# A change to a kernel

A Trainium2 kernel in raw Bass. Each change is traced through the code before it is run; then its result is given, and at the end why.

## The inputs

From the reference program:

~~~python
kernel_name = 'mk_flamingo_gated_d2_seqx_r4_70f2af'
~~~

The reference program's inputs, by name, type and shape:

~~~text
x: float32 [4, 512, 256]
ctx_1024: float32 [4, 64, 256]
mask_1x1xSxS2_ik0: int32 [1, 1, 512, 64]
g_xattn: float32 [2]
g_ffn: float32 [2]
L0_xattn_Wq: float32 [256, 256]
L0_xattn_Wk: float32 [256, 256]
L0_xattn_Wv: float32 [256, 256]
L0_xattn_Wo: float32 [256, 256]
L0_ffn_Wr: float32 [256, 8]
L0_ffn_br: float32 [8]
L0_ffn_W1: float32 [8, 256, 1024]
L0_ffn_b1: float32 [8, 1024]
L0_ffn_W2: float32 [8, 1024, 512]
L0_ffn_b2: float32 [8, 512]
L0_ffn_W3: float32 [8, 512, 256]
L0_ffn_b3: float32 [8, 256]
L1_xattn_Wq_w: float32 [256, 256]
L1_xattn_Wq_b: float32 [256]
L1_xattn_Wk_w: float32 [256, 256]
L1_xattn_Wk_b: float32 [256]
L1_xattn_Wv_w: float32 [256, 256]
L1_xattn_Wv_b: float32 [256]
L1_xattn_Wo_w: float32 [256, 256]
L1_xattn_Wo_b: float32 [256]
L1_ffn_gate_w: float32 [2, 256]
L1_ffn_w1: float32 [2, 256, 1024]
L1_ffn_b1: float32 [2, 1024]
L1_ffn_w2: float32 [2, 1024, 256]
L1_ffn_b2: float32 [2, 256]
L1_ffn_sw1: float32 [256, 1024]
L1_ffn_sb1: float32 [1024]
L1_ffn_sw2: float32 [1024, 256]
L1_ffn_sb2: float32 [256]
~~~

## The kernel

This version passes the check below. Parts that the changes do not touch are left out, as marked.

~~~python
import numpy as np
from contextlib import ExitStack
import concourse.bass as bass
from concourse import mybir
F32 = mybir.dt.float32
F32R = mybir.dt.float32r
BF16 = mybir.dt.bfloat16
I32 = mybir.dt.int32
ALU = mybir.AluOpType
ACT = mybir.ActivationFunctionType
AX = mybir.AxisListType
B, S, D = 4, 512, 256
# ... lines 13 to 15 left out
P = 128
T = B * S
NT = T // P
# ... lines 19 to 22 left out
E0, F1, F2 = 8, 1024, 512
E1, FH = 2, 1024
M1, M2, MH = F1 // P, F2 // P, FH // P
SLOT = 256
HALVES = SLOT // P
SLOTS0 = T // SLOT + E0 - 1
# ... lines 29 to 34 left out
BITS = 4
HIDDEN_BANKS = (2, 3, 6, 7)
# ... lines 37 to 44 left out
def normalise(nc, pool, mv, half, tmp, rstd, shift, step, count):
    def link(ins):
# ... lines 47 to 49 left out
        pool.wait_ge(step, count)
    link(nc.gpsimd.tensor_scalar(half, mv[:, :, 1], EPS, -0.5, ALU.add, ALU.mult))
    for _ in range(3):
# ... lines 53 to 58 left out
def normalise_on_vector(nc, dve, mv, var, tmp, rstd, shift, step, q):
    count = 7 * q
    def link(ins):
# ... lines 62 to 64 left out
        dve.wait_ge(step, count)
# ... lines 66 to 89 left out
def sigmoid_attention(nc, k, io):
# ... lines 91 to 93 left out
    LAST = len(NORMS) - 1
# ... lines 95 to 97 left out
    with ctx:
        def sb(name, shape, dt=F32):
            return ctx.enter_context(nc.sbuf_tensor(f"a_{name}", shape, dt))
# ... lines 101 to 122 left out
        warm = sb("warm", [P, 1])
# ... lines 124 to 129 left out
        wh_ok, wl_ok, kp_done, kT_ok, odd_ok, kzh_ok, kzl_ok = (
            sem(n) for n in ("wh_ok", "wl_ok", "kp_done", "kT_ok", "odd_ok", "kzh_ok", "kzl_ok"))
# ... lines 132 to 150 left out
        ps = k["ps"]
        block = ctx.enter_context(nc.Block(no_gpsimd_drain=True))
        @block.sync
        def _(sp):
# ... lines 155 to 179 left out
        def _(pool):
# ... lines 181 to 222 left out
            for q in range(1, LAST):
# ... lines 224 to 232 left out
                else:
# ... lines 234 to 237 left out
                    if b == 1:
# ... lines 239 to 242 left out
                        pool.dma_start(ex, k["xs0"][bass.ds(e * T, SLOT), :].rearrange("(t p) d -> p t d", p=P)).then_inc(ex_ld, 16)
# ... lines 244 to 246 left out
            pool.sem_inc(early.rows_out, 1)
            scatter(B - 2)
        @block.scalar
        def _(act):
            def input_hi(b):
                act.wait_ge(t1_done, b + 1)
                nc.scalar.activation(k["xT_hi"][:, b % 2], ps[:, 0:2, :], ACT.Copy).then_inc(th1_ok, 1)
            def q_hi(b):
# ... lines 255 to 257 left out
                nc.scalar.activation(qT_hi[:, b % 2], ps[:, 2:4, :], ACT.Copy).then_inc(qh_ok, 1)
# ... lines 259 to 265 left out
            def output_hi(b, c):
# ... lines 267 to 269 left out
                nc.scalar.activation(oT_hi[:, c], ps[:, 6 + c, :], ACT.Copy).then_inc(oh_ok, 1)
            act.wait_ge(i_ok, 5)
            flat = kz_hi[:].rearrange("p c b r a n -> p (c b r a n)").rearrange("p (a n) -> p a n", n=P)
            nc.scalar.activation(flat, k["ident"][:, None, :].to_broadcast([P, KZ // P, P]), ACT.Copy, scale=0.0).then_inc(kz0, 1)
            act.wait_ge(k["ctx_ld"], 16)
            nc.scalar.activation(ctx_hi[:], ctx_raw[:, :, :, None, :].to_broadcast([P, C, B, 2, KEYS]), ACT.Copy).then_inc(ctxh_ok, 1)
            act.wait_ge(wk_ld, 16)
            def weights_hi(w):
                nc.scalar.activation(w_hi[:, w], w_raw[:, w], ACT.Copy).then_inc(wh_ok, 1)
# ... lines 279 to 295 left out
            nc.scalar.activation(kT[:].rearrange("p c b n -> p c (b n)"), ps[:, 4:6, 0:B * KEYS], ACT.Copy).then_inc(kT_ok, 1)
            act.wait_ge(odd_ok, 1)
            act.wait_ge(kT_ok, 1)
            act.wait_ge(kz0, KZ_FILLS)
            def spread(j):
                for a in range(2):
                    r = slice(2 * HD * j, 2 * HD * (j + 1))
                    nc.scalar.activation(kz_hi[r, :, :, j, a, :].rearrange("p c b n -> p (c b) n"),
                                         kT[r].rearrange("p c b n -> p (c b) n"), ACT.Copy, scale=odd[r, a:a + 1]).then_inc(kzh_ok, 1)
# ... lines 305 to 309 left out
            for s in range(B + 1):
# ... lines 311 to 327 left out
                if s >= 1:
# ... lines 329 to 331 left out
                    nc.scalar.activation(xrT[:], ps[:, 0:2, :], ACT.Copy).then_inc(th2_ok, 1)
                if s < B:
                    output_hi(s, 1)
                if s == B - 1:
                    act.wait_ge(et_done, 1)
                    nc.scalar.activation(early.rows, ps[:, 5, :].rearrange("p (c n) -> p c n", c=C), ACT.Copy).then_inc(et_ok, 1)
# ... lines 338 to 342 left out
        def _(dve):
# ... lines 344 to 400 left out
            def place(b, bank):
# ... lines 402 to 486 left out
        def _(pe):
# ... lines 488 to 600 left out
            pe.wait_ge(kT_ok, 1)
# ... lines 602 to 639 left out
class EarlySlot:
# ... lines 641 to 643 left out
    def __init__(self, nc, k, sb):
# ... lines 645 to 648 left out
        self.nc, self.ps = nc, k["ps"]
        self.w1, self.w2, self.w3 = sb("w1_raw", [P, M1, C, P]), sb("w2_raw", [P, M2, M1, P]), sb("w3_raw", [P, M2, D])
        self.star, self.be = sb("star", [1, 1], I32), sb("star_be", [P, M1 + M2])
# ... lines 652 to 654 left out
        self.rows, self.h2 = k["xn"][:, HALVES:HALVES + C], k["xn"][:, TB:TB + M2]
        self.w1_ld, self.w2_ld, self.w3_ld, self.b_ld = (sem(n) for n in ("ew1_ld", "ew2_ld", "ew3_ld", "eb_ld"))
        self.done, self.gelu_ok, self.y_done, self.y_st = (sem(n) for n in ("eh_done", "eg_ok", "ey_done", "ey_st"))
        self.rows_out = sem("rows_out")
    def load(self, sp, io):
        e = sp.value_load(self.star[0:1, 0:1], min_val=0, max_val=E0 - 1)
        sp.dma_start(self.w1[:], io["W1"][bass.ds(e * P, P)]).then_inc(self.w1_ld, 16)
        sp.dma_start(self.be[:], io["b12"][:, bass.ds(e * (M1 + M2), M1 + M2)]).then_inc(self.b_ld, 16)
        sp.dma_start(self.w2[:], io["W2"][bass.ds(e * P, P)]).then_inc(self.w2_ld, 16)
        sp.dma_start(self.w3[:], io["W3"][bass.ds(e * P, P)]).then_inc(self.w3_ld, 16)
# ... lines 665 to 686 left out
    def third_layer(self, pe, parts):
        pe.wait_ge(self.w3_ld, 16)
        for j in parts:
            pe.wait_ge(self.gelu_ok, M1 + j + 1)
            for t in range(HALVES):
                last = self.nc.tensor.matmul(self.result(t), self.h2[:, j, t * P:(t + 1) * P], self.w3[:, j],
                                             start=j == 0, stop=j == M2 - 1)
                if j == M2 - 1:
                    last.then_inc(self.y_done, 1)
    def gelu(self, act, chunks):
        for m in chunks:
# ... lines 698 to 702 left out
            self.nc.scalar.activation(self.hidden(m), self.bank(m), ACT.Gelu, bias=self.be[:, m:m + 1]).then_inc(self.gelu_ok, 1)
class Head:
    AHEAD = 2
    NORMS = 2 * B
    def __init__(self, nc, k, sb, stack):
        def sem(name):
            return stack.enter_context(nc.semaphore(f"h_{name}"))
# ... lines 710 to 721 left out
    def gather(self, pool, b):
        for t in range(b * TB, (b + 1) * TB):
            pool.indirect_dma_start(out=self.k["xn"][:, t, :], out_offset=None, in_=self.k["ys0"],
                                    in_offset=bass.IndirectOffsetOnAxis(ap=self.k["back0"][:, t:t + 1], axis=0)).then_inc(self.yg_ok[b], 16)
# ... lines 726 to 741 left out
    def norm_chain(self, dve, q):
# ... lines 743 to 746 left out
        nc.vector.tensor_scalar(self.rstd[:, q].bitcast(I32), self.var[:].bitcast(I32), -0.5, float(RSQRT_SEED),
# ... lines 748 to 757 left out
def softmax_attention(nc, k, io):
# ... lines 759 to 768 left out
    with ctx:
        def sb(name, shape, dt=F32):
            return ctx.enter_context(nc.sbuf_tensor(f"s_{name}", shape, dt))
        def sem(name):
            return ctx.enter_context(nc.semaphore(f"s_{name}"))
# ... lines 774 to 782 left out
        mask_i, cap = sb("mask_i", [P, TB, KEYS], I32), sb("cap", [P, TB, KEYS])
# ... lines 784 to 803 left out
        ps = k["ps"]
# ... lines 805 to 809 left out
        def _(sp):
# ... lines 811 to 819 left out
            sp.wait_ge(s_done, NT // 2)
            for h in range(2):
                sp.dma_start(f32(sw2_lo(h)), k["fw"][1, E1, :, h * FH:(h + 1) * FH]).then_inc(f2_ld[h], 16)
        @block.gpsimd
        def _(pool):
            nc.gpsimd.memset(bo[:], 0.0).then_inc(bo0, 1)
# ... lines 826 to 832 stand in the diff
            pool.wait_ge(yg_ok[2], 16 * TB)
            head.gather(pool, 3)
            for n in range(NT + 1):
                if n < NT:
                    pool.wait_ge(mx_ok, n + 1)
                    nc.gpsimd.tensor_tensor(sc[:, n % 3], sc[:, n % 3], top[:, n % 2, :, None].to_broadcast([P, HEADS, KEYS]),
# ... lines 839 to 852 left out
        def _(act):
# ... lines 854 to 864 left out
            def transposed_hi(b, done, ok):
                act.wait_ge(done, b + 1)
                nc.scalar.activation(k["xT_hi"][:, :, b * S:(b + 1) * S], ps[:, 0:2, :], ACT.Copy).then_inc(ok, 1)
# ... lines 868 to 883 left out
            nc.scalar.activation(w_hi[:, WO], w_raw[:, 2 + WO], ACT.Copy).then_inc(wh_ok, 1)
# ... lines 885 to 887 left out
            for h in range(2):
                act.wait_ge(f1_ld[h], 16)
                nc.scalar.activation(sw1_hi(h), f32(sw1_lo(h)), ACT.Copy).then_inc(f1h_ok, 1)
            for n in range(TICKS):
# ... lines 892 to 897 left out
                if r == 3 and 0 <= b - 1 < B:
# ... lines 899 to 901 left out
                    nc.scalar.activation(oT_hi[:], ps[:, 2:4, :], ACT.Copy).then_inc(oh_ok, 1)
                if n in ROWS_AT:
                    transposed_hi(ROWS_AT[n], t2_done, th2_ok)
                if 2 <= n < NT + 2:
# ... lines 906 to 909 left out
                    nc.scalar.activation(pT[:, :, i * P:(i + 1) * P], ps[:, 4:6, :].rearrange("p a (j q) -> p (a j) q", q=P),
                                         ACT.Copy).then_inc(pc_ok, 1)
# ... lines 912 to 917 left out
                if n == NT:
                    act.wait_ge(s_done, NT)
                    for h in range(2):
                        act.wait_ge(f2_ld[h], 16)
                        nc.scalar.activation(sw2_hi(h), f32(sw2_lo(h)), ACT.Copy).then_inc(f2h_ok, 1)
# ... lines 923 to 925 left out
        def _(dve):
# ... lines 927 to 1042 left out
        def _(pe):
# ... lines 1044 to 1195 left out
def routing_steps(nc, k, L, sb, sem):
    E = E1 if L else E0
    lg, pos, meta, xs = (k[f"{n}{L}"] for n in ("lg", "pos", "meta", "xs"))
# ... lines 1199 to 1203 left out
    if L:
        spare = k["lg0"][:].rearrange("p t e -> p (t e)").rearrange("p (n e t) -> p n e t", e=E, t=NT)
        tot, inside, upto = (spare[:, i] for i in range(3))
        place = spare[:, 3].rearrange("p e t -> p (e t)").rearrange("p (t e) -> p t e", e=E)
    else:
        tot, inside, upto = (sb(n, [P, E, NT])[:] for n in ("tot", "inside", "upto"))
        place = sb("place", [P, NT, E])[:]
# ... lines 1211 to 1217 left out
    word = sb("word", [P, E])
    posf = top
    chain_s, consts, oh_ok, pre_ok, pos_ok, scat, meta_ok = (
        sem(n) for n in ("r_chain", "consts", "oh_ok", "pre_ok", "pos_ok", "scat", "meta_ok"))
    if L:
        exp_step = sem("exp_step")
    ps = k["ps"]
    def on_pool(pool, meanwhile):
        for e in range(E):
            nc.gpsimd.memset(rank[:, e:e + 1], float(E - e)).then_inc(consts, 1)
        for j in range(T // SLOT):
            nc.gpsimd.memset(step[:, j:j + 1], float(j * SLOT)).then_inc(consts, 1)
        nc.gpsimd.memset(ones[:], 1.0).then_inc(consts, 1)
        nc.gpsimd.memset(ends[:, 0:1], 0.0).then_inc(consts, 1)
        nc.gpsimd.memset(seen[:, 0:1], 0.0).then_inc(consts, 1)
        nc.gpsimd.memset(meta[:], 0).then_inc(consts, 1)
        nc.gpsimd.memset(inside, 1.0).then_inc(consts, 1)
        pool.wait_ge(consts, E + T // SLOT + 5)
        nc.gpsimd.memset(inside[:, :, 0:1], 0.0).then_inc(consts, 1)
        meanwhile()
        pool.wait_ge(pos_ok, 1)
        for t in range(NT):
            pool.indirect_dma_start(out=xs, out_offset=bass.IndirectOffsetOnAxis(ap=pos[:, t:t + 1], axis=0),
# ... lines 1241 to 1246 left out
    def on_dve(dve, between=lambda step: None):
# ... lines 1248 to 1258 left out
        dve.wait_ge(consts, E + T // SLOT + 6)
# ... lines 1260 to 1277 left out
        link(nc.vector.scalar_tensor_tensor(out=word[:], in0=ends[:, 1:E + 1], scalar=float(1 << BITS), in1=ends[:, 0:E],
                                            op0=ALU.mult, op1=ALU.add))
        link(nc.vector.scalar_tensor_tensor(out=word[:], in0=seen[:, 0:E], scalar=float(1 << 2 * BITS), in1=word[:],
                                            op0=ALU.mult, op1=ALU.add))
        nc.vector.tensor_copy(meta[0:1, 0:E], word[0:1, :]).then_inc(meta_ok, 1)
# ... lines 1283 to 1287 left out
        link(nc.vector.tensor_tensor(place, ps[:, 0, 0:NT * E].rearrange("p (t e) -> p t e", e=E),
                                     tot.rearrange("p e t -> p t e"), ALU.add))
        link(nc.vector.tensor_tensor(place, place, oh[:], ALU.mult))
        link(nc.vector.tensor_reduce(posf[:], place, AX.X, ALU.add))
# ... lines 1292 to 1298 left out
def slots_of(nc, eng, meta, e, most):
    word = eng.value_load(meta[0:1, bass.ds(e, 1)], min_val=0, max_val=(((E0 << BITS) + most) << BITS) + most)
    why = "the table is built with these bounds"
    n0 = nc.s_assert_within(eng.snap(word & ((1 << BITS) - 1)), 0, most - 1, skip_runtime_bounds_check_because=why)
    n1 = nc.s_assert_within(eng.snap((word >> BITS) & ((1 << BITS) - 1)), 0, most, skip_runtime_bounds_check_because=why)
    v = nc.s_assert_within(eng.snap(word >> 2 * BITS), 0, E0, skip_runtime_bounds_check_because=why)
    return n0, n1, v
def experts_phase(nc, k, io):
    BL = M1 + M2
    UNIT_BITS = (E0 * T // P).bit_length() - 1
    ctx = ExitStack()
    with ctx:
        def sb(name, shape, dt=F32):
            return ctx.enter_context(nc.sbuf_tensor(f"e_{name}", shape, dt))
# ... lines 1313 to 1319 left out
        w3_hi, w3_lo = (sb(n, [P, M2, D], F32R) for n in ("w3_hi", "w3_lo"))
        w2_hi, w2_lo = (k[n][:].rearrange("p b c n -> p (b c n)").rearrange("p (m j n) -> p m j n", m=M2, j=M1) for n in ("kz_hi", "kz_lo"))
# ... lines 1322 to 1327 left out
        RING = len(HIDDEN_BANKS)
# ... lines 1329 to 1331 left out
        warm = sb("warm", [P, 2])
        be, be_next = sb("be", [P, BL]), sb("be_next", [P, BL])
# ... lines 1334 to 1336 left out
        h32 = sb("h32", [P, RING, SLOT])
        h_hi, h_lo = sb("h_hi", [P, BL, SLOT], F32R), sb("h_lo", [P, BL, SLOT], F32R)
        yo = k["xn"][:, 0:HALVES]
        b_ld, w1_ld, w3_ld, xg_ld = (sem(n) for n in ("b_ld", "w1_ld", "w3_ld", "xg_ld"))
        y_st = k["y0_st"]
# ... lines 1342 to 1344 left out
        ps, meta, xs, ys = k["ps"], k["meta0"], k["xs0"], k["ys0"]
        LAST, UNITS, BLOCKS = B - 1, T // SLOT, T // P
# ... lines 1347 to 1349 left out
        step, over = sb("r_step", [P, BLOCKS]), sb("r_over", [P, E0, BLOCKS])
        slots, some, ends, seen, ones, word = (sb(n, [P, w]) for n, w in (
            ("r_slots", E0), ("r_some", E0), ("r_ends", E0 + 1), ("r_prior", E0 + 1), ("r_ones", E0), ("r_word", E0)))
        spare, count = sb("r_spare", [P, E0]), sb("r_count", [P, SLOTS0 + 1])
        past, rowf = sb("r_past", [P, SLOTS0 + 1, E0]), sb("r_rowf", [P, SLOTS0 + 1])
        rows = sb("r_rows", [1, SLOTS0 + 1], I32)
        skip, visit, visit_ok = sb("r_skip", [P, SLOTS0 + 1, E0]), sb("r_visit", [1, SLOTS0 + 1], I32), sem("visit_ok")
        rest, full, origin = sb("r_rest", [P, E0]), sb("r_full", [P, E0]), sb("r_start", [P, 2])
        counted, early_at, early_ok = sb("r_counted", [P, SLOTS0 + 1]), sb("r_early", [1, 1], I32), sem("early_ok")
        bounds, posy = sb("r_bounds", [P, E0]), sb("r_posy", [P, NT])
# ... lines 1360 to 1370 stand in the diff
        xu = sb("xu", [P, D])
        yu, hu, w1u = sb("yu", [P, D]), sb("hu", [P, BL, P]), sb("w1u", [P, M1, C, P])
        b3u, one = sb("b3u", [1, D]), sb("one", [1, P])
        u1_ld, u2_ld, u3_ld, ux_ld, ub3_ld = sem("u1_ld"), [sem(f"u2_ld{a}") for a in range(2)], sem("u3_ld"), sem("ux_ld"), sem("ub3_ld")
        ub1_ld, ub2_ld = sem("ub1_ld"), sem("ub2_ld")
        ut_done, ug_ok, uhb_done, ugelu_ok, uy_done, uy_used = (
            sem(n) for n in ("ut_done", "ug_ok", "uhb_done", "ugelu_ok", "uy_done", "uy_used"))
# ... lines 1378 to 1384 left out
        kb_ld, kp_done, vp_done, kT_ok, kTh_ok, kTl_ok = (sem(n) for n in ("kb_ld", "kp_done", "vp_done", "kT_ok", "kTh_ok", "kTl_ok"))
# ... lines 1386 to 1391 left out
        yu_st = k["yu_st"]
        UNIT_BANK = 1
        WORDS = (2 * SLOTS0 + 2 << UNIT_BITS) - 1
        def unit_word(eng, u):
            word = eng.value_load(words[0:1, bass.ds(u, 1)], min_val=0, max_val=WORDS)
            why = "the table is built with these bounds"
            block = nc.s_assert_within(eng.snap(word & ((1 << UNIT_BITS) - 1)), 0, E0 * BLOCKS - 1, skip_runtime_bounds_check_because=why)
            place = nc.s_assert_within(eng.snap(word >> UNIT_BITS), 0, 2 * SLOTS0 + 1, skip_runtime_bounds_check_because=why)
            return block, place
        def unit_expert(eng, u):
            return eng.value_load(whose[0:1, bass.ds(u, 1)], min_val=0, max_val=E0 - 1)
        def unit_count(eng):
            return eng.value_load(meta[0:1, E0 + 2:E0 + 3], min_val=1, max_val=E0)
        block = ctx.enter_context(nc.Block(no_gpsimd_drain=True))
        @block.sync
        def _(sp):
            sp.wait_ge(meta_ok, 4)
            sp.wait_ge(early.done, M1)
            with sp.Fori(0, E0) as e:
                n0, n1, v = slots_of(nc, sp, meta, e, SLOTS0)
                with sp.If(n0 < n1):
                    sp.wait_ge(w1l_ok, v * W1Q + 1)
                    sp.dma_start(w1_raw[:], io["W1"][bass.ds(e * P, P)]).then_inc(w1_ld, 16)
                    sp.wait_ge(be_ok, v + 1)
                    sp.dma_start(be_next[:], io["b12"][:, bass.ds(e * BL, BL)]).then_inc(b_ld, 16)
                    sp.wait_ge(xg_ld, 16)
                    sp.wait_ge(early.done, BL)
                    for h in range(2):
                        sp.wait_ge(w2l_ok, v * M2 + (h + 1) * M2 // 2)
                        cols = slice(h * M2 // 2, (h + 1) * M2 // 2)
                        sp.dma_start(w2_raw[:, cols], io["W2"][bass.ds(e * P, P), cols]).then_inc(w2_ld[h], 16)
                    sp.wait_ge(w3l_ok, v + 1)
                    sp.wait_ge(early.y_done, HALVES)
                    sp.dma_start(w3_raw[:], io["W3"][bass.ds(e * P, P)]).then_inc(w3_ld, 16)
                sp.end_ifs()
            visits = sp.value_load(meta[0:1, E0:E0 + 1], min_val=1, max_val=E0)
            sp.wait_ge(be_ok, visits + 1)
            sp.dma_start(be_next[:, 0:M1], io["b12"][:, 0:M1]).then_inc(w1_ld, 16)
            sp.dma_start(be_next[:, M1:BL], io["b12"][:, M1:BL]).then_inc(b_ld, 16)
            for which in range(2):
                for f in range(E1 + 1):
                    if which and f == 0:
                        sp.wait_ge(w2l_ok, visits * M2 + M2)
# ... lines 1435 to 1440 left out
            sp.wait_ge(rows_ok, 4)
            block, _ = unit_word(sp, 0)
            sp.dma_start(xu[:], xs[bass.ds(block * P, P), :]).then_inc(ux_ld, 16)
            units = unit_count(sp)
            with sp.Fori(0, units) as u:
                e = unit_expert(sp, u)
                ahead, _ = unit_word(sp, u + 1)
                sp.wait_ge(uhb_done, u * BL + M1)
                sp.dma_start(w1u[:], io["W1"][bass.ds(e * P, P)]).then_inc(u1_ld, 16)
                sp.wait_ge(uhb_done, u * BL + M1 + 1)
# ... lines 1451 to 1464 stand in the diff
            def bucket_of(s):
                block = pool.value_load(rows[0:1, bass.ds(s, 1)], min_val=0, max_val=E0 * UNITS)
                return xs[bass.ds(block * SLOT, SLOT), :].rearrange("(t p) d -> p t d", p=P)
            def result_in_front_of(s):
                place = pool.value_load(result_at[0:1, bass.ds(s, 1)], min_val=0, max_val=2 * SLOTS0 + 1)
                return ys[bass.ds(place * P, SLOT), :].rearrange("(t p) d -> p t d", p=P)
            def slot(s, e=None):
# ... lines 1472 to 1474 left out
                if e is not None:
                    pool.dma_start(b3e[:], io["b3"][:, bass.ds(e * D, D)]).then_inc(b3_ld, 16)
                pool.dma_start(result_in_front_of(s), yo).then_inc(y_st, 16)
            for j in range(BLOCKS):
                nc.gpsimd.memset(step[:, j:j + 1], float(j * P)).then_inc(consts, 1)
            nc.gpsimd.memset(ones[:], 1.0).then_inc(consts, 1)
            nc.gpsimd.memset(ends[:, 0:1], 0.0).then_inc(consts, 1)
            nc.gpsimd.memset(seen[:, 0:1], 0.0).then_inc(consts, 1)
            nc.gpsimd.memset(first[:, 0:1], 0.0).then_inc(consts, 1)
# ... lines 1484 to 1489 stand in the diff
            for j in range(SLOTS0 + 1):
                nc.gpsimd.memset(count[:, j:j + 1], float(j)).then_inc(consts, 1)
            pool.wait_ge(r_pos_ok, 1)
            for t in range(LAST * TB, NT):
                pool.indirect_dma_start(out=xs, out_offset=bass.IndirectOffsetOnAxis(ap=k["pos0"][:, t:t + 1], axis=0),
                                        in_=k["xn"][:, t, :], in_offset=None).then_inc(k["scat0"], 16)
            nc.clear_and_free_semaphores(k["spent"])
            nc.gpsimd.memset(warm[:], 0.0).then_inc(zero_ok, 1)
            e = pool.value_load(early.star[0:1, 0:1], min_val=0, max_val=E0 - 1)
            pool.dma_start(b3e[:], io["b3"][:, bass.ds(e * D, D)]).then_inc(b3_ld, 16)
            pool.wait_ge(rows_ok, 1)
# ... lines 1501 to 1505 left out
            pool.sem_inc(yu_st, 16)
# ... lines 1507 to 1510 left out
            with pool.Fori(0, E0) as e:
                n0, n1, v = slots_of(nc, pool, meta, e, SLOTS0)
# ... lines 1513 to 1520 left out
            pool.dma_start(result_in_front_of(n1), yo).then_inc(y_st, 16)
            pool.wait_ge(early_ok, 1)
            place = pool.value_load(early_at[0:1, 0:1], min_val=HALVES, max_val=2 * SLOTS0)
            pool.wait_ge(y_used, HALVES)
            pool.dma_start(ys[bass.ds(place * P, SLOT), :].rearrange("(t p) d -> p t d", p=P), early.y).then_inc(early.y_st, 16)
            pool.wait_ge(gate_ok, 1)
            pool.wait_ge(need_ok, 1)
            needs = [pool.value_load(meta[0:1, E0 + 3 + b:E0 + 4 + b], min_val=0, max_val=E0) for b in range(Head.AHEAD)]
# ... lines 1529 to 1535 stand in the diff
        @block.scalar
        def _(act):
            def slot(s, v=None):
                for m in range(BL):
                    act.wait_ge(hb_done, s * BL + m + 2)
                    act.wait_ge(hl_ok, s * BL + m + 1)
                    nc.scalar.activation(h32[:, m % RING], ps[:, HIDDEN_BANKS[m % RING], 0:SLOT], ACT.Gelu,
                                         bias=be[:, m:m + 1]).then_inc(gelu_ok, 1)
                    if v is not None and m in W2_AT:
# ... lines 1545 to 1547 left out
                        nc.scalar.activation(w2_hi[:, i], w2_raw[:, i], ACT.Copy).then_inc(w2h_ok, 1)
                    if v is not None and m == W3_AT:
                        act.wait_ge(w3_ld, 16 * v + 16)
                        act.wait_ge(y_done, (s + 1) * HALVES + 1)
                        nc.scalar.activation(w3_hi[:], w3_raw[:], ACT.Copy).then_inc(w3h_ok, 1)
                    if m == M1 - 1:
                        transposed(s + 1)
            def transposed(s):
                act.wait_ge(gt_done, s + 1)
# ... lines 1557 to 1563 stand in the diff
                    w = slice(h * Q1, (h + 1) * Q1)
                    nc.scalar.activation(w1_hi[:, w], w1_raw[:, w], ACT.Copy).then_inc(w1h_ok, 1)
            early.gelu(act, range(early.SPLIT, BL))
            act.wait_ge(zero_ok, 1)
            first_weights(0)
            transposed(0)
            act.wait_ge(meta_ok, 4)
            with act.Fori(0, E0) as e:
                n0, n1, v = slots_of(nc, act, meta, e, SLOTS0)
                with act.If(n0 < n1):
                    nc.scalar.activation(warm[:, 1:2], warm[:, 0:1], ACT.Gelu)
                    act.wait_ge(be_ok, v + 2)
                    slot(n0, v)
                    with act.If(n0 + 1 < n1):
                        with act.Fori(n0 + 1, n1) as s:
                            slot(s)
                    act.end_ifs()
                    first_weights(v + 1)
                act.end_ifs()
# ... lines 1583 to 1594 stand in the diff
                    if m == M1:
                        act.wait_ge(ub2_ld, 16 * u + 16)
                    act.wait_ge(uhb_done, u * BL + BL + m + 1)
                    nc.scalar.activation(hu[:, m], ps[:, HIDDEN_BANKS[m % RING], 0:P], ACT.Gelu,
# ... lines 1599 to 1609 stand in the diff
                dve.wait_ge(gh_ok, s + 1)
                nc.vector.tensor_tensor(gT_lo[:], ps[:, 0, :].rearrange("p (c n) -> p c n", c=C), f32(gT_hi[:]),
                                        ALU.subtract).then_inc(gl_ok, 1)
            def finish(s, loads):
                dve.wait_ge(b3_ld, 16 * loads)
                dve.wait_ge(y_st, 16 * s)
# ... lines 1616 to 1618 left out
            def slot(s, v, first):
                for m in range(BL):
                    n = s * BL + m
                    dve.wait_ge(gelu_ok, n + 1 + RING)
                    nc.vector.tensor_copy(h_hi[:, m], h32[:, m % RING]).then_inc(hh_ok, 1)
                    dve.wait_ge(hh_ok, n + 1)
                    nc.vector.tensor_tensor(h_lo[:, m], h32[:, m % RING], f32(h_hi[:, m]), ALU.subtract).then_inc(hl_ok, 1)
                    if m == FINISH_AT and not first:
                        finish(s, v + 2)
                    if first:
                        for i in W2_LOW_AT.get(m, ()):
                            dve.wait_ge(w2h_ok, v * M2 + i + 1)
# ... lines 1631 to 1636 left out
            for start, by in ((hl_ok, RING), (w1l_ok, 1), (w2l_ok, M2), (w3l_ok, 1), (be_ok, 1)):
                dve.sem_inc(start, by)
# ... lines 1639 to 1648 left out
            dve.wait_ge(consts, CONSTS)
            link(nc.vector.tensor_tensor(rest[:], ps[:, 1, TB * E0:(TB + 1) * E0], early.gap[:], ALU.add))
            link(nc.vector.tensor_tensor(over[:], rest[:, :, None].to_broadcast([P, E0, BLOCKS]),
                                         step[:, None, :].to_broadcast([P, E0, BLOCKS]), ALU.is_gt))
# ... lines 1653 to 1659 left out
            link(nc.vector.scalar_tensor_tensor(out=word[:], in0=ends[:, 1:E0 + 1], scalar=float(1 << BITS), in1=ends[:, 0:E0],
                                                op0=ALU.mult, op1=ALU.add))
            link(nc.vector.scalar_tensor_tensor(out=word[:], in0=seen[:, 0:E0], scalar=float(1 << 2 * BITS), in1=word[:],
                                                op0=ALU.mult, op1=ALU.add))
            nc.vector.tensor_copy(meta[0:1, 0:E0], word[0:1, :]).then_inc(meta_ok, 1)
# ... lines 1665 to 1670 left out
            link(nc.vector.scalar_tensor_tensor(out=counted[:], in0=count[:], scalar=origin[:, 0:1], in1=count[:], op0=ALU.is_ge, op1=ALU.add))
            link(nc.vector.tensor_scalar(spare[:], full[:], -1.0, float(UNITS), ALU.mult, ALU.add))
            link(nc.vector.tensor_tensor(past[:], count[:, :, None].to_broadcast([P, SLOTS0 + 1, E0]),
                                         ends[:, None, 1:E0 + 1].to_broadcast([P, SLOTS0 + 1, E0]), ALU.is_ge))
            link(nc.vector.tensor_tensor(skip[:], past[:], spare[:, None, :].to_broadcast([P, SLOTS0 + 1, E0]), ALU.mult))
            link(nc.vector.tensor_reduce(rowf[:], skip[:], AX.X, ALU.add))
            link(nc.vector.tensor_tensor(rowf[:], rowf[:], counted[:], ALU.add))
            nc.vector.tensor_copy(rows[:], rowf[0:1, :]).then_inc(rows_ok, 1)
            link(nc.vector.tensor_tensor(skip[:], past[:], half[:, None, :].to_broadcast([P, SLOTS0 + 1, E0]), ALU.mult))
            link(nc.vector.tensor_reduce(rowf[:], skip[:], AX.X, ALU.add))
            link(nc.vector.scalar_tensor_tensor(out=rowf[:], in0=counted[:], scalar=float(HALVES), in1=rowf[:], op0=ALU.mult, op1=ALU.add))
            nc.vector.tensor_scalar(result_at[:, 1:SLOTS0 + 2], rowf[0:1, :], float(HALVES), None, ALU.add).then_inc(rows_ok, 1)
            link(nc.vector.tensor_tensor(past[:], past[:], some[:, None, :].to_broadcast([P, SLOTS0 + 1, E0]), ALU.mult))
# ... lines 1684 to 1686 left out
            link(nc.vector.tensor_tensor_scan(first[:, 1:E0 + 1], ones[:], blocks[:], 0.0, ALU.mult, ALU.add))
            link(nc.vector.tensor_scalar(word_u[:], count[:, 0:E0], float(BLOCKS), float(HALVES << UNIT_BITS), ALU.mult, ALU.add))
            link(nc.vector.scalar_tensor_tensor(out=word_u[:], in0=full[:], scalar=float(HALVES + (HALVES << UNIT_BITS)), in1=word_u[:],
                                                op0=ALU.mult, op1=ALU.add))
            link(nc.vector.scalar_tensor_tensor(out=word_u[:], in0=first[:, 0:E0], scalar=float(1 << UNIT_BITS), in1=word_u[:],
                                                op0=ALU.mult, op1=ALU.add))
# ... lines 1693 to 1702 stand in the diff
                                         bounds[:, None, :].to_broadcast([P, NT, E0]), ALU.is_ge))
            link(nc.vector.tensor_tensor(after[:], after[:], spare[:, None, :].to_broadcast([P, NT, E0]), ALU.mult))
            link(nc.vector.tensor_reduce(gone[:], after[:], AX.X, ALU.add))
            link(nc.vector.tensor_scalar(gone[:], gone[:], -float(P), float(SLOT), ALU.mult, ALU.add))
            link(nc.vector.tensor_tensor(posy[:], posy[:], gone[:], ALU.add))
            nc.vector.tensor_copy(k["back0"][:], posy[:]).then_inc(rows_ok, 1)
# ... lines 1709 to 1731 left out
            with dve.Fori(0, E0) as e:
                n0, n1, v = slots_of(nc, dve, meta, e, SLOTS0)
                with dve.If(n0 < n1):
# ... lines 1735 to 1740 left out
                    dve.wait_ge(gelu_ok, n1 * BL + RING)
# ... lines 1742 to 1753 left out
            for m in range(C):
                last = nc.vector.tensor_scalar(kT.rearrange("p (b c n) -> p b c n", b=B, c=C)[:, :, m, :],
                                               ps[:, UNIT_BANK, m * B * KEYS:(m + 1) * B * KEYS].rearrange("p (b n) -> p b n", b=B),
                                               bk[:, m:m + 1], None, ALU.add)
            last.then_inc(kT_ok, 1)
            dve.wait_ge(kT_ok, 1)
# ... lines 1760 to 1781 left out
        def _(pe):
# ... lines 1783 to 1789 left out
            def slot(s, v):
                pe.wait_ge(gl_ok, s + 1)
                for m in range(M1):
                    if m % Q1 == 0:
                        pe.wait_ge(w1l_ok, W1Q * v + m // Q1 + 2)
                    pe.wait_ge(gelu_ok, s * BL + m + 1)
                    for c in range(C):
                        last = mm3(nc, ps[:, HIDDEN_BANKS[m % RING], 0:SLOT], w1_hi[:, m, c], w1_lo[:, m, c], gT_hi[:, c], gT_lo[:, c], c == 0, c == C - 1)
                    last.then_inc(hb_done, 1)
                transpose_slot(s + 1)
                for m in range(M2):
                    pe.wait_ge(gelu_ok, s * BL + M1 + m + 1)
                    out = ps[:, HIDDEN_BANKS[m % RING], 0:SLOT]
                    if m == 0:
                        pe.wait_ge(w2h_ok, v * M2 + 1)
                        for j in range(M1):
                            pe.wait_ge(hl_ok, s * BL + j + 1 + RING)
                            nc.tensor.matmul(out, w2_hi[:, m, j], h_hi[:, j], start=j == 0, stop=False)
                            nc.tensor.matmul(out, w2_hi[:, m, j], h_lo[:, j], start=False, stop=False)
                    pe.wait_ge(w2l_ok, (v + 1) * M2 + m + 1)
# ... lines 1810 to 1816 left out
                pe.wait_ge(y_used, HALVES * s + 2)
                for j in range(M2):
                    pe.wait_ge(hl_ok, s * BL + M1 + j + 1 + RING)
                    for t in range(HALVES):
                        r = slice(t * P, (t + 1) * P)
                        last = mm3(nc, ps[:, 4 + t, 0:D], h_hi[:, M1 + j, r], h_lo[:, M1 + j, r], w3_hi[:, j], w3_lo[:, j], j == 0, j == M2 - 1)
                        if j == M2 - 1:
                            last.then_inc(y_done, 1)
            pe.sem_inc(hb_done, 1)
            pe.sem_inc(y_done, HALVES + 1)
            pe.sem_inc(uhb_done, BL)
            pe.sem_inc(uy_done, 1)
            early.first_layer(pe, range(early.SPLIT, M1))
            pe.wait_ge(r_oh_ok, 1)
            ranked, below, ones = ps[:, 1, 0:TB * E0].rearrange("p (t e) -> p t e", e=E0), k["below"][:], k["ones_b"][:]
            nc.tensor.matmul(ps[:, 1, TB * E0:(TB + 1) * E0], ones, k["r_seen"], start=True, stop=False)
            for i in range(TB):
                nc.tensor.matmul(ps[:, 1, TB * E0:(TB + 1) * E0], ones, r_oh[:, i], start=False, stop=i == TB - 1)
            rank_rows(nc, ranked, below, ones, r_oh[:], k["r_seen"], k["r_base"]).then_inc(r_ranked, 1)
            for m in range(M2):
                early.second_layer(pe, m)
            pe.wait_ge(meta_ok, 4)
            transpose_slot(0)
            early.third_layer(pe, range(M2))
            pe.wait_ge(visit_ok, 1)
            total = pe.value_load(meta[0:1, E0 + 1:E0 + 2], min_val=1, max_val=SLOTS0)
            with pe.Fori(0, total) as s:
                v = pe.value_load(visit[0:1, bass.ds(s, 1)], min_val=0, max_val=E0 - 1)
                slot(s, v)
            def transpose_unit(u):
                pe.wait_ge(ux_ld, 16 * u + 16)
                for c in range(C):
                    last = nc.tensor.transpose(ps[:, 0, c * P:(c + 1) * P], xu[:, c * P:(c + 1) * P], k["ident"][:])
                last.then_inc(ut_done, 1)
            pe.wait_ge(gl_ok, total + 1)
            transpose_unit(0)
            pe.wait_ge(k["wa_ld"], 32)
            for m in range(C):
                for c in range(C):
                    last = nc.tensor.matmul(ps[:, UNIT_BANK, m * B * KEYS:(m + 1) * B * KEYS], k["w_raw"][:, 0, c, m * P:(m + 1) * P],
                                            k["ctx_raw"][:, c].rearrange("p b n -> p (b n)"), start=c == 0, stop=c == C - 1)
            last.then_inc(kp_done, 1)
            pe.wait_ge(y_used, HALVES * total + HALVES)
            pe.wait_ge(twice_ok, 1)
            for b in range(B):
# ... lines 1862 to 1865 left out
            units = unit_count(pe)
            with pe.Fori(0, units) as u:
                pe.wait_ge(ug_ok, u + 1)
                pe.wait_ge(u1_ld, 16 * u + 16)
                for m in range(M1):
                    pe.wait_ge(ugelu_ok, u * BL + m + 1)
                    for c in range(C):
                        last = nc.tensor.matmul(ps[:, HIDDEN_BANKS[m % RING], 0:P], w1u[:, m, c], guT[:, c], start=c == 0, stop=c == C - 1)
                    last.then_inc(uhb_done, 1)
                transpose_unit(u + 1)
                for m in range(M2):
                    if m % (M2 // 2) == 0:
                        pe.wait_ge(u2_ld[m // (M2 // 2)], 16 * u + 16)
                    pe.wait_ge(ugelu_ok, u * BL + M1 + m + 1)
                    for j in range(M1):
                        if m == 0:
                            pe.wait_ge(ugelu_ok, u * BL + j + 1 + RING)
                        last = nc.tensor.matmul(ps[:, HIDDEN_BANKS[m % RING], 0:P], w2_raw[:, m, j], hu[:, j], start=j == 0, stop=j == M1 - 1)
                    last.then_inc(uhb_done, 1)
                pe.wait_ge(u3_ld, 16 * u + 16)
                pe.wait_ge(uy_used, u + 1)
                pe.wait_ge(kT_ok, 1)
                for j in range(M2):
                    pe.wait_ge(ugelu_ok, u * BL + M1 + j + 1 + RING)
                    nc.tensor.matmul(ps[:, UNIT_BANK, 0:D], hu[:, M1 + j], w3_raw[:, j], start=j == 0, stop=False)
                pe.wait_ge(ub3_ld, 16 * u + 16)
                nc.tensor.matmul(ps[:, UNIT_BANK, 0:D], one[:], b3u[:], start=False, stop=True).then_inc(uy_done, 1)
            pe.wait_ge(head.n1_ok, 1)
            pe.wait_ge(ug_ok, units + 1)
            for c in range(C):
                if c == UNIT_BANK:
                    pe.wait_ge(uy_used, units + 1)
# ... lines 1898 to 1900 left out
def last_ffn_phase(nc, k, io, out):
    FF = E1 + 1
    UNITS = T // SLOT
    PB = UNITS // B
    ctx = ExitStack()
    with ctx:
        def sb(name, shape, dt=F32):
            return ctx.enter_context(nc.sbuf_tensor(f"f_{name}", shape, dt))
        def sem(name):
            return ctx.enter_context(nc.semaphore(f"f_{name}"))
# ... lines 1911 to 1935 left out
        RING = len(HIDDEN_BANKS)
# ... lines 1937 to 1939 left out
        b_ld, wh_ok, wl_ok, xg_ld, y_st, got, x_ok, o_st = (
            sem(n) for n in ("b_ld", "wh_ok", "wl_ok", "xg_ld", "y_st", "got", "x_ok", "o_st"))
# ... lines 1942 to 1945 left out
        ps, meta, xs, ys = k["ps"], k["meta1"], k["xs1"], k["ys1"]
# ... lines 1947 to 1953 left out
        def _(sp):
# ... lines 1955 to 1965 left out
        def _(pool):
            def slot(s):
                pool.wait_ge(gt_done, s + 1)
                pool.dma_start(xg, xs[bass.ds((s + 1) * SLOT, SLOT), :].rearrange("(t p) d -> p t d", p=P)).then_inc(xg_ld, 16)
                pool.wait_ge(y_used, HALVES * (s + PB) + HALVES + 2)
                pool.dma_start(ys[bass.ds(s * SLOT, SLOT), :].rearrange("(t p) d -> p t d", p=P), yo).then_inc(y_st, 16)
            route.pool(pool, lambda: nc.gpsimd.memset(tick[:], 0.0).then_inc(tick_ok, 1))
            pool.dma_start(ys[SLOTS1 * SLOT:(SLOTS1 + 1) * SLOT, :].rearrange("(t p) d -> p t d", p=P), yg[:, 0:HALVES, :]).then_inc(y_st, 16)
            pool.dma_start(xg, xs[0:SLOT, :].rearrange("(t p) d -> p t d", p=P)).then_inc(xg_ld, 16)
            pool.wait_ge(route.meta_ok, 2)
            for e in range(E1):
                n0, n1, _ = slots_of(nc, pool, meta, e, SLOTS1)
# ... lines 1978 to 1981 left out
            pool.wait_ge(y_st, n1 * 16 + 16)
# ... lines 1983 to 1986 left out
            for t in range(NT):
                if t % 4 == 0 and t:
                    pool.wait_ge(got, 16 * t)
                pool.indirect_dma_start(out=yg[:, t, :], out_offset=None, in_=ys,
                                        in_offset=bass.IndirectOffsetOnAxis(ap=k["pos1"][:, t:t + 1], axis=0)).then_inc(got, 16)
        @block.scalar
        def _(act):
            def weights_hi(n):
                act.wait_ge(w_ld[n % LOADS], 16 * (n // LOADS + 1))
                hi, lo = parts(n)
                nc.scalar.activation(hi, f32(lo), ACT.Copy).then_inc(wh_ok, 1)
            def hidden(q, f, between=lambda m: None):
                for m in range(MH):
                    act.wait_ge(hb_done, q * MH + m + 1)
                    act.wait_ge(hl_ok, q * MH + m + 1)
                    nc.scalar.activation(h32[:, m % RING], ps[:, HIDDEN_BANKS[m % RING], 0:SLOT], ACT.Relu,
                                         bias=b1[:, f * MH + m:f * MH + m + 1]).then_inc(relu_ok, 1)
                    between(m)
            def transposed(s):
                act.wait_ge(gt_done, s + 1)
                nc.scalar.activation(gT_hi[:], ps[:, 0, :].rearrange("p (c n) -> p c n", c=C), ACT.Copy).then_inc(gh_ok, 1)
            act.sem_inc(relu_ok, RING)
# ... lines 2009 to 2013 left out
            for e in range(E1):
                n0, n1, _ = slots_of(nc, act, meta, e, SLOTS1)
# ... lines 2016 to 2023 left out
        def _(dve):
# ... lines 2025 to 2037 left out
            def hidden(q, between=lambda m: None):
                for m in range(MH):
                    n = q * MH + m
                    dve.wait_ge(relu_ok, n + 1 + RING)
                    nc.vector.tensor_copy(h_hi[:, m], h32[:, m % RING]).then_inc(hh_ok, 1)
                    dve.wait_ge(hh_ok, n + 1)
                    nc.vector.tensor_tensor(h_lo[:, m], h32[:, m % RING], f32(h_hi[:, m]), ALU.subtract).then_inc(hl_ok, 1)
# ... lines 2045 to 2056 left out
            dve.sem_inc(hl_ok, RING)
            dve.sem_inc(y_used, 2)
# ... lines 2059 to 2077 left out
            for e in range(E1):
                n0, n1, _ = slots_of(nc, dve, meta, e, SLOTS1)
                with dve.If(n0 < n1):
                    with dve.Fori(n0, n1) as s:
                        hidden(s + PB)
                        transposed(s + 1)
                        dve.wait_ge(y_st, 16 * s + 16)
# ... lines 2085 to 2100 left out
            dve.sem_inc(x_ok, 1)
        @block.tensor
        def _(pe):
# ... lines 2104 to 2110 left out
            def unit(q, f, xh, xl, between=lambda: None):
                for m in range(MH):
                    pe.wait_ge(relu_ok, q * MH + m + 1)
                    w = slice(m * P, (m + 1) * P)
                    for c in range(C):
                        last = mm3(nc, ps[:, HIDDEN_BANKS[m % RING], 0:SLOT], *w1(f, c, w), xh(c), xl(c), c == 0, c == C - 1)
                    last.then_inc(hb_done, 1)
                between()
                for t in range(HALVES):
                    pe.wait_ge(y_used, HALVES * q + t + 1)
                    r = slice(t * P, (t + 1) * P)
                    for j in range(MH):
                        if t == 0:
                            pe.wait_ge(hl_ok, q * MH + j + 1 + RING)
                        last = mm3(nc, ps[:, 4 + t, 0:D], h_hi[:, j, r], h_lo[:, j, r], *w2(f, j), j == 0, j == MH - 1)
                    last.then_inc(y_done, 1)
            def shared(q, u):
                unit(q, E1, lambda c: k["xT_hi"][:, c, bass.ds(u * SLOT, SLOT)],
                     lambda c: k["xT_lo"][:, c, bass.ds(u * SLOT, SLOT)])
# ... lines 2130 to 2143 left out
            for e in range(E1):
                n0, n1, _ = slots_of(nc, pe, meta, e, SLOTS1)
# ... lines 2146 to 2152 left out
def build(nc, io, out):
    ctx = ExitStack()
    with ctx:
        def sb(name, shape, dt=F32):
            return ctx.enter_context(nc.sbuf_tensor(name, shape, dt))
        k = {
            "ps": ctx.enter_context(nc.psum_tensor("psum", [P, 8, 512], F32)),
# ... lines 2160 to 2168 left out
            "pos0": sb("pos0", [P, NT], I32), "pos1": sb("pos1", [P, NT], I32),
            "meta0": sb("meta0", [1, E0 + 5], I32), "meta1": sb("meta1", [1, E1 + 1], I32),
        }
        k["spent"] = []
        table = k["lg1"][:].rearrange("p t e -> p (t e)")
# ... lines 2174 to 2176 left out
        k["scat0"], k["y0_st"], k["yu_st"] = (ctx.enter_context(nc.semaphore(n)) for n in ("scat0", "y0_st", "yu_st"))
# ... lines 2178 to 2185 left out
        with ExitStack() as outer:
            def osb(name, shape, dt=F32):
                return outer.enter_context(nc.sbuf_tensor(name, shape, dt))
            k["zeros"] = osb("zeros", [P, 1024 // P * D])
            k["early"] = EarlySlot(nc, k, osb)
            with ExitStack() as inner:
                def isb(name, shape, dt=F32):
                    return inner.enter_context(nc.sbuf_tensor(name, shape, dt))
# ... lines 2194 to 2252 left out
~~~

## The check

Each version is built for the chip and then run in the instruction-level simulator with its race detector on. The run must end, and the outputs must be finite and agree with the reference within bounds. A version can fail by a data race, a semaphore race, a deadlock, NaN or inf, wrong values, a read of memory that it has not written, or a refusal by the build. The simulator fills memory that was never written with NaN and refuses most reads of bytes that still belong to an earlier tile. The race detector takes semaphore waits and drains, with what follows from them, as order. Queue order serves between TensorE's matmuls and transposes, except in the row-tile case below; on another engine it does not order a compute instruction's write after an earlier compute instruction's read, whatever the distance. It also counts as data races, when nothing orders them, two engines on one PSUM bank and 32-partition quadrant, reads included; two matmuls from different row tiles of one tiling mode into one bank and quadrant; and two Pool instructions in which different Q7 cores both read or both write the same 16 partitions, the cores being counted from each operand's start partition. A wait on an engine's compute instruction covers its earlier compute instructions. Most reads of SBUF or PSUM bytes last written under another tensor's name are refused, padding included.

## Change 1, to the kernel above

~~~diff
--- before.py
+++ after.py
@@ -826,7 +826,7 @@
             nc.gpsimd.memset(gate[:], 0.0).then_inc(gate_ok, 1)
             pool.wait_ge(gate_ok, 1)
             units = pool.value_load(k["meta0"][0:1, E0 + 2:E0 + 3], min_val=1, max_val=E0)
-            pool.wait_ge(k["yu_st"], units * 16 + 16)
+            pool.wait_ge(k["yu_st"], units * 16 + 32)
             nc.gpsimd.tensor_tensor(gate[:, 1:2], gate[:, 0:1], gate[:, 0:1], ALU.add).then_inc(gate_ok, 1)
             pool.wait_ge(gate_ok, 2)
             head.gather(pool, 2)
@@ -1360,11 +1360,12 @@
         after, gone = sb("r_after", [P, NT, E0]), sb("r_gone", [P, NT])
         consts, r_link, r_oh_ok, r_ranked, r_pos_ok, meta_ok, rows_ok = (
             sem(n) for n in ("consts", "r_link", "r_oh_ok", "r_ranked", "r_pos_ok", "meta_ok", "rows_ok"))
-        CONSTS = BLOCKS + SLOTS0 + 1 + E0 + 8
+        CONSTS = BLOCKS + SLOTS0 + 1 + E0 + 9
         blocks, half, first, upto, word_u = (sb(n, [P, w]) for n, w in (
             ("r_blocks", E0), ("r_half", E0), ("r_first", E0 + 1), ("r_upto", E0 + 1), ("r_wordu", E0)))
         mine, theirs, wordf = sb("r_mine", [P, E0 + 2, E0]), sb("r_theirs", [P, E0 + 2, E0]), sb("r_wordf", [P, E0 + 2])
-        words, whose = (sb(n, [1, E0 + 2], I32) for n in ("r_words", "r_whose"))
+        shifted, whose = sb("r_words", [1, E0 + 3], I32), sb("r_whose", [1, E0 + 2], I32)
+        words = shifted[:, 1:]
         result_at = sb("r_result", [1, SLOTS0 + 2], I32)
         beu1, beu2 = sb("beu1", [P, M1]), sb("beu2", [P, M2])
         guT = sb("guT", [P, C, P])
@@ -1451,14 +1452,15 @@
                 sp.dma_start(beu1[:], io["b12"][:, bass.ds(e * BL, M1)]).then_inc(ub1_ld, 16)
                 for a in range(2):
                     sp.wait_ge(uhb_done, u * BL + M1 + (a + 1) * M2 // 2)
+                    if a:
+                        sp.wait_ge(ut_done, u + 1)
                     cols = slice(a * M2 // 2, (a + 1) * M2 // 2)
                     sp.dma_start(w2_raw[:, cols], io["W2"][bass.ds(e * P, P), cols]).then_inc(u2_ld[a], 16)
+                sp.dma_start(xu[:], xs[bass.ds(ahead * P, P), :]).then_inc(ux_ld, 16)
                 sp.wait_ge(uy_done, u + 1)
                 sp.dma_start(w3_raw[:], io["W3"][bass.ds(e * P, P)]).then_inc(u3_ld, 16)
                 sp.dma_start(beu2[:], io["b12"][:, bass.ds(e * BL + M1, M2)]).then_inc(ub2_ld, 16)
-                sp.wait_ge(ut_done, u + 1)
                 sp.dma_start(b3u[:], io["b3"][0:1, bass.ds(e * D, D)]).then_inc(ub3_ld, 16)
-                sp.dma_start(xu[:], xs[bass.ds(ahead * P, P), :]).then_inc(ux_ld, 16)
             sp.wait_ge(fw_st, 16 * 2 * (E1 + 1))
         @block.gpsimd
         def _(pool):
@@ -1484,6 +1486,7 @@
             nc.gpsimd.memset(upto[:, 0:1], 0.0).then_inc(consts, 1)
             nc.gpsimd.memset(result_at[:], 0).then_inc(consts, 1)
             nc.gpsimd.memset(meta[:], 0).then_inc(consts, 1)
+            nc.gpsimd.memset(shifted[:, 0:1], 0).then_inc(consts, 1)
             nc.gpsimd.memset(one[:], 1.0).then_inc(consts, 1)
             for e in range(E0):
                 nc.gpsimd.memset(bounds[:, e:e + 1], float((e + 1) * T)).then_inc(consts, 1)
@@ -1529,7 +1532,7 @@
             pool.wait_ge(y_st, n1 * 16 + 16)
             pool.wait_ge(early.y_st, 16)
             for b in range(Head.AHEAD):
-                pool.wait_ge(yu_st, needs[b] * 16 + 16)
+                pool.wait_ge(yu_st, needs[b] * 16 + 32)
                 nc.gpsimd.tensor_tensor(gate[:, 1:2], gate[:, 0:1], gate[:, 0:1], ALU.add).then_inc(gate_ok, 1)
                 pool.wait_ge(gate_ok, b + 2)
                 head.gather(pool, b)
@@ -1557,7 +1560,6 @@
                 nc.scalar.activation(gT_hi[:], ps[:, 0, :].rearrange("p (c n) -> p c n", c=C), ACT.Copy).then_inc(gh_ok, 1)
             act.sem_inc(gelu_ok, RING)
             act.sem_inc(ugelu_ok, RING)
-            act.sem_inc(uy_used, 1)
             def first_weights(v):
                 act.wait_ge(w1_ld, 16 * v + 16)
                 for h in range(1, W1Q):
@@ -1583,12 +1585,20 @@
             def unit_transposed(u):
                 act.wait_ge(ut_done, u + 1)
                 nc.scalar.activation(guT[:], ps[:, 0, 0:C * P].rearrange("p (c n) -> p c n", c=C), ACT.Copy).then_inc(ug_ok, 1)
+            def result_before(u):
+                word = act.value_load(shifted[0:1, bass.ds(u, 1)], min_val=0, max_val=WORDS)
+                place = nc.s_assert_within(act.snap(word >> UNIT_BITS), 0, 2 * SLOTS0 + 1, skip_runtime_bounds_check_because="the table is built with these bounds")
+                act.wait_ge(uy_done, u + 1)
+                act.wait_ge(yu_st, 16 * u + 16)
+                nc.scalar.activation(yu[:], ps[:, UNIT_BANK, 0:D], ACT.Copy).then_inc(uy_used, 1)
+                act.wait_ge(uy_used, u + 1)
+                act.dma_start(ys[bass.ds(place * P, P), :], yu[:]).then_inc(yu_st, 16)
             unit_transposed(0)
             act.wait_ge(rows_ok, 4)
+            act.wait_ge(y_st, 16)
             units = unit_count(act)
+            nc.scalar.activation(warm[:, 1:2], warm[:, 0:1], ACT.Gelu)
             with act.Fori(0, units) as u:
-                _, place = unit_word(act, u)
-                nc.scalar.activation(warm[:, 1:2], warm[:, 0:1], ACT.Gelu)
                 for m in range(BL):
                     if m == 0:
                         act.wait_ge(ub1_ld, 16 * u + 16)
@@ -1599,11 +1609,9 @@
                                          bias=beu1[:, m:m + 1] if m < M1 else beu2[:, m - M1:m - M1 + 1]).then_inc(ugelu_ok, 1)
                     if m == M1 - 1:
                         unit_transposed(u + 1)
-                act.wait_ge(uy_done, u + 2)
-                act.wait_ge(yu_st, 16 * u + 16)
-                nc.scalar.activation(yu[:], ps[:, UNIT_BANK, 0:D], ACT.Copy).then_inc(uy_used, 1)
-                act.wait_ge(uy_used, u + 2)
-                act.dma_start(ys[bass.ds(place * P, P), :], yu[:]).then_inc(yu_st, 16)
+                    if m == RING - 1:
+                        result_before(u)
+            result_before(units)
         @block.vector
         def _(dve):
             def transposed(s):
@@ -1693,10 +1701,10 @@
             link(nc.vector.tensor_tensor(mine[:], count[:, 0:E0 + 2, None].to_broadcast([P, E0 + 2, E0]),
                                          upto[:, None, 0:E0].to_broadcast([P, E0 + 2, E0]), ALU.is_equal))
             link(nc.vector.tensor_tensor(mine[:], mine[:], half[:, None, :].to_broadcast([P, E0 + 2, E0]), ALU.mult))
-            for of_e, table in ((word_u[:], words), (count[:, 0:E0], whose)):
+            for of_e, table in ((word_u[:], words), (count[:, 0:E0], whose[:])):
                 link(nc.vector.tensor_tensor(theirs[:], mine[:], of_e[:, None, :].to_broadcast([P, E0 + 2, E0]), ALU.mult))
                 link(nc.vector.tensor_reduce(wordf[:], theirs[:], AX.X, ALU.add))
-                nc.vector.tensor_copy(table[:], wordf[0:1, :]).then_inc(rows_ok, 1)
+                nc.vector.tensor_copy(table, wordf[0:1, :]).then_inc(rows_ok, 1)
             link(nc.vector.tensor_scalar(spare[:], blocks[:], -1.0, float(BLOCKS), ALU.mult, ALU.add))
             link(nc.vector.tensor_copy(posy[:], k["pos0"][:]))
             link(nc.vector.tensor_tensor(after[:], posy[:, :, None].to_broadcast([P, NT, E0]),
~~~

### Trace

1. The hunks, in order.
- Softmax pool and experts pool: `yu_st` thresholds rise from `+ 16` to `+ 32`.
- Tables: `words` becomes `shifted[:, 1:]` of an `[1, E0 + 3]` int32 tensor. `CONSTS` rises by one, with one more Pool memset.
- SP: the `xu` load and its `ut_done` wait move ahead of the `uy_done` wait.
- ACT: the `uy_used` seed goes. `result_before(u)` reads PSUM bank 1 at `m == RING - 1`, and once more after the loop. A `y_st` wait is added and the warm-up Gelu leaves the loop.
- DVE: `table[:]` becomes `table`, with `whose[:]` passed.

2. Table and constants. `words` covers columns 1 to 10 of 11, matching the `[P, E0 + 2]` result in `wordf`. Column 0 is written by `memset(shifted[:, 0:1], 0).then_inc(consts, 1)` under the same name. DVE waits `CONSTS`, now one more, before raising any `rows_ok`. The order of raises is `rows`, `result_at`, `words`, `whose`, so ACT's `rows_ok, 4` covers every column. The largest index is `units` ≤ 8, inside 11. `words[0:1, bass.ds(u, 1)]` slices an access pattern, which is ordinary. This place closes on `act.wait_ge(rows_ok, 4)`.

3. `yu_st` counts. Pool seeds 16. `result_before(0)` needs 16 and its store raises the count to 32. `result_before(1)` needs 32 and stores unit 0, giving 48. The last, `result_before(units)`, gives 16·units + 32. The softmax wait asks exactly that, and `needs[b] * 16 + 32` means that `needs[b]` real results have landed. Each store waits for the full earlier count, so two stores never share the semaphore in flight. The Trainium skill's DMA page warns of exactly that sharing; here it does not occur.

4. Where does the dummy store go? `shifted[0]` is 0, so place is 0 and rows 0 to 127 of `ys` are written. Slot 0's dump through `result_at[0] = 0` also writes there. `finish` waits `y_st, 16 * s` before rewriting `yo`, so the dumps go one at a time, and `act.wait_ge(y_st, 16)` means the first has landed. Real places begin at `HALVES`, and `gone` adds `SLOT` to the gather rows, so row 0 is not gathered. The write-write pair closes on the new wait.

5. `uy_used` and `uy_done`. PE seeds `uy_done` with 1.
- Unit 0: `result_before(0)` is satisfied at `uy_done, 1` and raises `uy_used` to 1. PE's third layer waits `uy_used, 1` and then raises `uy_done` to 2.
- Unit 1: ACT waits `uy_done, 2`, raises `uy_used` to 2, and PE waits 2.
- After the loop: `result_before(units)` waits `units + 1` and raises `uy_used` to `units + 1`, which PE's head transpose into bank 1 awaits.

At unit 0 PE needs ACT for Gelus and for the copies that raise `ug_ok` and `uy_used`, and ACT's m = 3 Gelu needs just the first four hidden blocks. There is no cycle, and for units ≥ 1 the writes and reads of bank 1 are ordered both ways.

6. SP reorder, with BL = 12 and `uhb_done` seeded at 12.
- u = 0: the w2 waits 10 and 12 are met by the seed. `ut_done, 1` is met by `transpose_unit(0)`, which precedes the PE loop. `xu` is loaded for unit 1, making `ux_ld` 32, which `transpose_unit(1)` awaits.
- u = 1: waits 20, 21, 22 and 24 on `uhb_done`, then `ut_done, 2`; all come from unit 0 before its third layer ends. `uy_done, 2` follows.
- Last: `ahead` is word `units`, a zero word if unused, hence block 0, and PE transposes it harmlessly.

The `xu` overwrite stays behind the transpose that read it, and `b3u` still follows `uy_done`, whose matmul was its reader. Nothing is lost by moving the wait.

7. `yu` and the warm-up. `yu` is rewritten only after the previous store's full count, and its DMA follows `uy_used, u + 1`. The Gelu warm-up reads `warm[:, 0:1]`, set before `zero_ok`. Dropping it from each trip affects no data.

8. Which data does `result_before(0)` read from bank 1? Before the change the first read of bank 1 by ACT in this loop was after unit 0's third layer. Now it precedes that layer. The bank holds key-projection output, from PE matmuls into `ps[:, UNIT_BANK, m * B * KEYS:...]`. The values are discarded at place 0. PE's writes come before its `uhb_done` increments of unit 0, which ACT awaited for m = 0 to 3, so PE against ACT is ordered.

9. Who else uses bank 1 then? DVE does: `nc.vector.tensor_scalar(kT..., ps[:, UNIT_BANK, ...], bk[:, m:m + 1], None, ALU.add)`, whose last instruction raises `kT_ok`. It reads the same bank in all quadrants. The Trainium skill's PSUM page lists ScalarE-read with VectorE-read on one bank and quadrant among the collisions, and the check counts reads. Is ACT's dummy read ordered after `kT_ok`?

PE waits `kT_ok, 1` only after the second layer, directly before the third. Previously ACT's read needed `uy_done, 2`, which follows that wait, so the order came for free. Now ACT needs only `uy_done, 1`, the seed.

10. Search for another chain from DVE's key read to ACT's read at unit 0, m = 3.
- ACT's own waits: `ut_done`, `rows_ok`, `y_st, 16`, `ub1_ld`, `uhb_done` up to 16, `yu_st, 16`. The ACT text from `unit_transposed` onward is all printed and has no `kT_ok`.
- PE ahead of those `uhb_done` increments: `gl_ok, total + 1`, `ux_ld` and `wa_ld`; `y_used, HALVES * total + HALVES`, raised by the last expert result; `twice_ok`; then `ug_ok`, `u1_ld` and `ugelu_ok`. The `gl_ok` and `y_used` counts belong to expert slots, and no printed line places them behind the key read.
- SP ahead of `w1u` and `beu1`: `uhb_done` seeds and `rows_ok`, and earlier waits such as `be_ok` and `w2l_ok`, plus a few omitted lines.

The increment of `twice_ok` is left out. If it stood behind the key read on DVE it would supply order. PE's separate later `kT_ok` wait would then be superfluous, which argues that it does not. In reverse, DVE's key read waits on nothing that ACT does after its bank read. The printed lines leave the two reads unordered.

11. Weighing. Counts, table, addresses, SP order and the end of the loop hold. The riskiest new access is the dummy read of bank 1, moved ahead of PE's `kT_ok` wait with no replacement. A slow DVE may still be copying keys while ACT reads the bank. The forecast is a PSUM bank race between ScalarE and VectorE, subject to the unprinted `twice_ok` producer.

Verdict before the run: it fails with a data race (chance of passing: 36 in 100).

### Result

The version failed with a data race.

~~~text
PsumBankConflict: PSUM bank conflict (core 0): DVE READ(psum) and the earlier Activation READ(psum) both use PSUM bank 1, partitions 0-31, and nothing orders them: the earlier instruction is Activation instruction #216 and engine DVE is only synchronized with Activation instructions through #209.
Prior Instruction I-2477 : ACT Activation wait:S[yu_st]>=R[Activation_tmp_2439] out=[dt.float32@e_yu_set:[[256, 128], [1, 256]]] in=[dt.float32@psum_set+512:[[4096, 128], [1, 256]], 0, 1, 0] func=ActivationFunctionType.Copy  update:S[e_uy_used]++1
Current Instruction I-3021 : DVE TensorScalarPtr wait:S[e_kp_done]>=1 out=[dt.float32@e_xg_set:[[512, 128], [128, 4], [1, 64]]] in=[dt.float32@psum_set+512:[[4096, 128], [1, 256]], dt.float32@e_bk_set:[[2, 128], [1, 1]]] op0=AluOpType.add reverse0=False op1=AluOpType.bypass reverse1=False apply_transpose=False is_tensor_scalar_addr=False is_scalar_tensor_tensor=False is_tensor_tensor_scan=False negate_second_output=False 
~~~

## Trying a fix

Steps 9 and 10 found this fault. In the message, ACT's I-2477, #216, is the `yu` copy of `result_before(0)`; DVE's I-3021 is the `kT` `tensor_scalar` behind `kp_done`. Both read bank 1, and DVE knows ACT only through #209. The repair puts ACT's read behind `kT_ok`.

~~~diff
--- before.py
+++ after.py
@@ -1589,4 +1589,5 @@
                 word = act.value_load(shifted[0:1, bass.ds(u, 1)], min_val=0, max_val=WORDS)
                 place = nc.s_assert_within(act.snap(word >> UNIT_BITS), 0, 2 * SLOTS0 + 1, skip_runtime_bounds_check_because="the table is built with these bounds")
+                act.wait_ge(kT_ok, 1)
                 act.wait_ge(uy_done, u + 1)
                 act.wait_ge(yu_st, 16 * u + 16)
~~~

`kT_ok` is raised by the last key `tensor_scalar`, and the wait covers DVE's earlier ones, so each ACT read of bank 1 follows them. No count moves. The risk is a cycle, if an unprinted DVE line ahead of the key read awaits a Gelu of the unit loop. PE raises `kp_done` before its loop and the message shows DVE synchronized only through #209, so that is unlikely. A second fault, hidden in the moved stores or loads, remains possible. Chance of passing: 86 in 100.

The patched version passed the check.

The check found no second fault in the patched version, which was not run on a chip. The patch cures the fault: the bank 1 reads of ACT's `result_before` now follow DVE's key read. It gives up the overlap of the two at unit 0, where ACT's later Gelus also wait. PE's `pe.wait_ge(kT_ok, 1)` in the loop is now implied by its `uy_used` wait. Calling a cycle "unlikely" rested on left-out DVE lines.

## Why change 1 failed

The deciding rule is in the check: two engines on one PSUM bank and quadrant must be ordered, reads included. Before the change the order was inherited, since ACT waited `uy_done` 2, which PE raises only after its own `kT_ok` wait. The Trainium skill's PSUM page says that such colliding reads mostly return wrong data. ACT's value is discarded, but DVE's is the keys, so a chip would be harmed if the reads overlapped (not run).

The trace in hindsight. The forecast was right. Step 9 decided it: ACT "needs only `uy_done`, 1, the seed", while the only printed wait on `kT_ok` in this phase outside DVE was PE's, before the third layer. Steps 3 and 6 hold as well: `yu_st` ends at 16·units + 32, and with BL = 8 + 4 = 12 the w2 waits are 10, 12, 22 and 24.

Step 10 rested on the left-out producer of `twice_ok` and argued from PE's later wait that it gives no order. The message settles that: ACT's read, which comes after PE's `twice_ok` wait, was not ordered against DVE's key read. The message reports the direction of step 10's other remark, that DVE waits on nothing ACT does after its read.

To carry over. When a PSUM read is moved ahead of a wait it used to inherit through another engine's semaphore, list every engine that may still read or write that bank and quadrant, since on trn2 a ScalarE read against a VectorE read collides even if one result is discarded.
